# A change to a kernel

A Trainium2 kernel in raw Bass for eight cores. Each change is traced through the code before it is run; then its result is given, and at the end why.

## The inputs

From the reference program:

~~~python
kernel_name = 'mk_prb_d1_jaxref_2048_a8fe0f'
def setup_inputs(seed: int = 0):
    np.random.seed(seed)
    _w = jnp.asarray
    def _L0_attn_setup():
        import jax, jax.numpy as jnp
        import numpy as np
        D_MODEL = 2048
        N_HEADS = 16
        D_K = D_MODEL // N_HEADS
        EPS = 1e-06
        key = jax.random.key(seed)
        ks = jax.random.split(key, 9)
        s = 1.0 / np.sqrt(D_MODEL)
        return {'x': jax.random.normal(ks[0], (4, 4096, D_MODEL), dtype=jnp.float32), 'Wq': jax.random.normal(ks[1], (D_MODEL, D_MODEL), dtype=jnp.float32) * s, 'bq': jnp.zeros((D_MODEL,), dtype=jnp.float32), 'Wk': jax.random.normal(ks[2], (D_MODEL, D_MODEL), dtype=jnp.float32) * s, 'bk': jnp.zeros((D_MODEL,), dtype=jnp.float32), 'Wv': jax.random.normal(ks[3], (D_MODEL, D_MODEL), dtype=jnp.float32) * s, 'bv': jnp.zeros((D_MODEL,), dtype=jnp.float32), 'Wo': jax.random.normal(ks[4], (D_MODEL, D_MODEL), dtype=jnp.float32) * s, 'bo': jnp.zeros((D_MODEL,), dtype=jnp.float32)}
    _L0_attn_in = _L0_attn_setup()
    def _L0_ffn_setup():
        import jax, jax.numpy as jnp
        import numpy as np
        HIDDEN = 2048
        INTER = 5504
        LUT_SIZE = 16
        def _ghost_linear(x, idx, lut):
            w = lut[idx]
            return jnp.einsum('bsh,oh->bso', x, w)
        key = jax.random.key(seed)
        k_x, k_lut, k_g, k_u, k_d = jax.random.split(key, 5)
        x = jax.random.normal(k_x, (2, 4096, HIDDEN), dtype=jnp.float32)
        lut = jax.random.normal(k_lut, (LUT_SIZE,), dtype=jnp.float32) * 0.02
        gate_idx = jax.random.randint(k_g, (INTER, HIDDEN), 0, LUT_SIZE, dtype=jnp.int32)
        up_idx = jax.random.randint(k_u, (INTER, HIDDEN), 0, LUT_SIZE, dtype=jnp.int32)
        down_idx = jax.random.randint(k_d, (HIDDEN, INTER), 0, LUT_SIZE, dtype=jnp.int32)
        return {'x': x, 'lut': lut, 'gate_idx': gate_idx, 'up_idx': up_idx, 'down_idx': down_idx}
    _L0_ffn_in = _L0_ffn_setup()
    _d = {
        "L0_attn_x": _L0_attn_in["x"],
        "L0_attn_Wq": _L0_attn_in["Wq"],
        "L0_attn_bq": _L0_attn_in["bq"],
        "L0_attn_Wk": _L0_attn_in["Wk"],
        "L0_attn_bk": _L0_attn_in["bk"],
        "L0_attn_Wv": _L0_attn_in["Wv"],
        "L0_attn_bv": _L0_attn_in["bv"],
        "L0_attn_Wo": _L0_attn_in["Wo"],
        "L0_attn_bo": _L0_attn_in["bo"],
        "L0_ffn_lut": _L0_ffn_in["lut"],
        "L0_ffn_gate_idx": _L0_ffn_in["gate_idx"],
        "L0_ffn_up_idx": _L0_ffn_in["up_idx"],
        "L0_ffn_down_idx": _L0_ffn_in["down_idx"],
    }
    _x0 = _d["L0_attn_x"]
    _d["L0_attn_x"] = jax.random.normal(jax.random.fold_in(jax.random.key(seed), 1), (2, 4096, 2048), dtype=_x0.dtype)
    del _x0
    return _d
~~~

## The kernel

This version passes the check below. Parts that the changes do not touch are left out, as marked.

~~~python
import contextlib
import numpy as np
import ml_dtypes
import concourse.bass as bass
import concourse.mybir as mybir
from concourse.bass_utils import run_bass_kernel_spmd
F32 = mybir.dt.float32
BF16 = mybir.dt.bfloat16
I8 = mybir.dt.int8
I32 = mybir.dt.int32
U16 = mybir.dt.uint16
U8 = mybir.dt.uint8
AF = mybir.ActivationFunctionType
ALU = mybir.AluOpType
D = 2048
H = 16
S = 4096
T = 1024
NT = 32
OT = 8
DC = 16
IC = 43
NG = 2 * IC
NK = 3 * IC
NU = 4 * NT
NS = 3
WCH = 16
NW3 = 6
NVF = 6
LN_EPS = 1e-5
Z_EPS = 1e-6
def unit(u):
    if u < 32:
        return u % 8, u // 8
    return 8 + (u - 32) // 4, (u - 32) % 4
def first_unit(t):
    return t if t < OT else 32 + 4 * (t - OT)
def vec_pairs(k):
    if k < 56:
        return 0 if k % 8 in (0, 3, 6) else 1
    if k < 64:
        return 1
    if k < 96:
        return 2 if k % 4 == 3 else 1
    return 1 if k % 4 == 3 else 2
def act_planes(k):
    return 8 - vec_pairs(k)
def ring_no(k, i):
    return 7 * k + (i - 1, i, i if i < VEC2 else i + 1)[vec_pairs(k)]
def min_needs(k, m):
    return PL0[k] + (m + 2, m + 1, m + 1 if m < VEC2 else m)[vec_pairs(k)]
# ... lines 52 to 55 left out
PL_ALL = PL0[NK]
# ... lines 57 to 59 left out
def planes_by_unit():
    out, n = [], 2
    for u in range(NU):
        if u >= 5:
            n += 2 if u < 7 else (4 if u % 5 == 0 else 3)
        out.append(n)
    return out
KW = 8
PL_A = planes_by_unit()
PL_Q = [PL_A[-1] + 13 * (g + 1) // 8 for g in range(2 * H)]
KS = 0
while PL0[KS + 2] <= PL_Q[-1]:
    KS += 2
PL_G = [PL_Q[-1] + 6 * (ic + 1) + (ic + 1) // 8 for ic in range(IC)]
PL_D = [PL_G[-1] + 43 + 46 * q for q in range(4)]
NCH = WCH + IC
NEV = NCH - 8 - (WCH - 1) + 1
def tile_at(planes):
    return max(k for k in range(NK + 1) if PL0[k] <= planes)
PRE_K = [tile_at(PL_G[-1]) + d for d in (2, 9, 16, 23)]
KA = tile_at(PL_A[NU - 7]) + 2
KF = tile_at(PL_Q[20])
KACT = tile_at(PL_G[IC - 4])
def gi_sync(k):
    return k < KW + 2 or KA <= k < KS + 2
def gi_act(k):
    return k >= KACT
def gi_count(k):
    return sum(1 for i in range(k % 2, k + 1, 2) if gi_sync(i) == gi_sync(k) and gi_act(i) == gi_act(k))
OIC = 4
def build():
    nc = bass.Bass("TRN2", target_bir_lowering=False, dynamic_dma_scratch_size=4096)
    xb = nc.dram_tensor("xb", [S, D], F32, kind="ExternalInput").ap()
    wk = nc.dram_tensor("wk", [4, 128, DC * 512], F32, kind="ExternalInput").ap()
    wv = nc.dram_tensor("wv", [4, 128, DC * 512], F32, kind="ExternalInput").ap()
    wq = nc.dram_tensor("wq", [4, 128, DC * 512], F32, kind="ExternalInput").ap()
    wo = nc.dram_tensor("wo", [4, 128, WCH * 512], F32, kind="ExternalInput").ap()
    bk = nc.dram_tensor("bk", [1, D], F32, kind="ExternalInput").ap()
    bv = nc.dram_tensor("bv", [128, D], F32, kind="ExternalInput").ap()
    xt = nc.dram_tensor("xt", [NT - OT, 128, D], F32, kind="ExternalInput").ap()
    bq = nc.dram_tensor("bq", [128, H], F32, kind="ExternalInput").ap()
    bo = nc.dram_tensor("bo", [128, D], F32, kind="ExternalInput").ap()
    gidx = nc.dram_tensor("gidx", [NK, 128, 2 * D], I8, kind="ExternalInput").ap()
    lut16 = nc.dram_tensor("lut16", [1, 16], F32, kind="ExternalInput").ap()
    dkc = nc.dram_tensor("dkc", [128, NT], F32, kind="ExternalInput").ap()
    epr = nc.dram_tensor("epr", [1, T], F32, kind="ExternalInput").ap()
    eye_in = nc.dram_tensor("eye_in", [128, 128], BF16, kind="ExternalInput").ap()
    y = nc.dram_tensor("y", [T, D], F32, kind="ExternalOutput").ap()
    wh = nc.dram_tensor("wh", [NK, 128, D], BF16, kind="Internal").ap()
    mrow = nc.dram_tensor("mrow", [NT - OT, 128], F32, kind="Internal").ap()
    rd = nc.dram_tensor("rd", [H, T], F32, kind="Internal").ap()
    es = contextlib.ExitStack()
    with es:
        def sb(stack, name, shape, dt):
            return stack.enter_context(nc.sbuf_tensor(name, shape, dt))
        def ps(name, shape, dt):
            return es.enter_context(nc.psum_tensor(name, shape, dt))
        def sem(name):
            return es.enter_context(nc.semaphore(name))
# ... lines 119 to 141 left out
        ksum = sb(es, "ksum", [128, H], F32)
        hi = sb(es, "hi", [128, 8], F32)
        lo = sb(es, "lo", [128, 8], F32)
        swf = sb(es, "swf", [128, 8], F32)
        swi = sb(es, "swi", [128, 8], I32)
# ... lines 147 to 150 left out
        w3r = [sb(es, f"w3r{i}", [128, D], BF16) for i in range(NW3)]
        xoB = [sb(es, f"xo{i}", [128, 512], F32) for i in (4, 5, 6, 7)]
        gi = [sb(es, f"gi{i}", [128, 2 * D], I8) for i in range(2)]
        pln = [sb(es, f"pln{i}", [128, D], U16) for i in range(NS)]
# ... lines 155 to 186 left out
        QT = sb(esQ, "QT", [128, H, T], BF16)
# ... lines 188 to 203 left out
        esF = contextlib.ExitStack()
        hT = sb(esF, "hT", [128, IC, T], BF16)
        wo_s0 = sb(esF, "wo_s0", [128, 8, 512], BF16)
        sb(esF, "pad_f", [128, 1024], BF16)
# ... lines 208 to 216 left out
        wo_s2 = sb(esD, "wo_s2", [128, 8, 512], BF16)
        xo = [sb(esD, f"xo{i}", [128, 512], F32) for i in range(4)] + xoB
        esD.close()
        wos = [wo_s0, wo_s1, wo_s2]
        kvb = [ps(f"kvb{i}", [128, 512], F32) for i in range(5)]
        pp = [ps(f"pp{i}", [128, 512], F32) for i in range(2)]
        with nc.psum_tensor("ps_t", [128, 8, 128], BF16) as ps_t:
            pass
        ps_o = ps("ps_o", [128, 512], F32)
        bank = kvb + pp
# ... lines 227 to 231 left out
        ps_u = kvb[4][:].bitcast(BF16).rearrange("p (a b) -> p a b", a=8)
        dbank = [kvb[4], pp[0], pp[1], ps_o, kvb[0], kvb[1], kvb[2], kvb[3]]
        s_lut = sem("s_lut")
        s_eye = sem("s_eye")
# ... lines 236 to 298 left out
        s_ch = sem("s_ch")
        s_d = sem("s_d")
        s_xo = [sem(f"s_xo{i}") for i in range(8)]
        s_pre = [sem(f"s_pre{i}") for i in range(8)]
        s_ye = sem("s_ye")
        s_y = [sem(f"s_y{i}") for i in range(8)]
        def x_slot(t):
            return t % 4
        def x_round(t):
            return t // 4 + 1
        def xn_slot(t):
            return t % 3
        def xT(t, dc):
            if t < OT:
                return xown[:, dc, t * 128 : (t + 1) * 128]
            return xmid[t % 2][:, dc, :]
        def xT_half(t, g):
            return xown[:, g * 8 : (g + 1) * 8, t * 128 : (t + 1) * 128]
        def gi_sem(k):
            return (s_gia if gi_act(k) else s_gis if gi_sync(k) else s_gi)[k % 2]
        def dec_idx(eng, k):
            if k >= 2:
                eng.wait_ge(s_pl, PL0[k - 1])
                if vec_pairs(k - 2):
                    eng.wait_ge(s_mn, 7 * (k - 2) + (1, 1, VEC2 + 1)[vec_pairs(k - 2)])
            eng.dma_start(out=gi[k % 2][:], in_=gidx[k, :, :]).then_inc(gi_sem(k), 16)
        def dec_out(eng, k):
            eng.wait_ge(s_mn, 7 * (k + 1))
            eng.dma_start(out=wh[k, :, :], in_=wdec[k % 2][:].bitcast(BF16)).then_inc((s_whs if k < KS else s_wh)[k % 2], 16)
        def wh_done(eng, k):
            if k < KS:
                eng.wait_ge(s_whs[k % 2], 16 * (k // 2 + 1))
            else:
                eng.wait_ge(s_wh[k % 2], 16 * ((k - KS) // 2 + 1))
        rsc = []
        act_at = [0, 0]
        def dec_act(scalar, upto):
            while PL0[act_at[0]] + act_at[1] < min(upto, PL_ALL):
                k, i = act_at
                if i == 0:
                    scalar.wait_ge(s_e, k + 1)
                if i == 0 and vec_pairs(k) == 0:
                    if k >= 2:
                        wh_done(scalar, k - 2)
# ... lines 343 to 349 left out
                scalar.activation(out[:], gi[k % 2][:].bitcast(BF16), AF.Abs, bias=bi8[:, p : p + 1],
                                  scale=rsc[p]).then_inc(s_pl, 1)
                if i == 0 and k + 1 < NK and gi_act(k + 1):
                    dec_idx(scalar, k + 1)
                act_at[1] += 1
                if act_at[1] == act_planes(k):
                    act_at[0], act_at[1] = k + 1, 0
        def dec_code(vector, k):
            w32 = gi[k % 2][:].bitcast(I32)
            vector.wait_ge(gi_sem(k), 16 * gi_count(k))
            vector.tensor_scalar(w32, w32, 0x0E010E01, 0x30003000, ALU.bitwise_and,
                                 ALU.bitwise_or).then_inc(s_e, 1)
        def pair_no(k):
            return 2 * PAIR0[k]
        def pair_xor(vector, k, i, w):
            vector.tensor_scalar(w[:].bitcast(I32), gi[k % 2][:].bitcast(I32), swi[:, i : i + 1], None,
                                 ALU.bitwise_xor).then_inc(s_pr, 1)
        def pair_pick(vector, i, w):
            vector.tensor_scalar(w[:], w[:], hi[:, i : i + 1], lo[:, i : i + 1], ALU.mult,
                                 ALU.max).then_inc(s_pr, 1)
        dve_at = [0]
        def dec_dve(vector, upto):
            while dve_at[0] < 7 * NK:
                k, m = divmod(dve_at[0], 7)
                need = min_needs(k, m)
                if need > upto:
                    return
                v, nxt = vec_pairs(k), vec_pairs(k + 1) if k + 1 < NK else 0
                w2 = pln[(7 * k + VEC2) % NS]
                if not (v == 2 and m == VEC2):
                    vector.wait_ge(s_pl, need)
                if m == 0:
                    if v:
                        vector.wait_ge(s_pr, pair_no(k) + 2)
                elif m in (1, 3) or (m == 2 and v < 2):
                    vector.drain()
                else:
                    vector.wait_ge(s_mn, 7 * k + m)
                vector.tensor_tensor(wdec[k % 2][:], wdec[k % 2][:], pln[(7 * k + m) % NS][:],
                                     ALU.min).then_inc(s_mn, 1)
                if v == 2 and m == 1:
                    vector.wait_ge(s_mn, 7 * k + 1)
                    pair_xor(vector, k, 6, w2)
                elif v == 2 and m == 2:
                    vector.wait_ge(s_pr, pair_no(k) + 3)
                    pair_pick(vector, 6, w2)
                elif m == 3 and k + 1 < NK:
                    dec_code(vector, k + 1)
                elif m == 4 and nxt:
                    vector.wait_ge(s_e, k + 2)
                    if k >= 1:
                        wh_done(vector, k - 1)
                    pair_xor(vector, k + 1, 7, wdec[(k + 1) % 2])
                elif m == 5 and nxt:
                    vector.wait_ge(s_pr, pair_no(k + 1) + 1)
                    pair_pick(vector, 7, wdec[(k + 1) % 2])
                dve_at[0] += 1
        def ln_root(scalar, t):
            scalar.wait_ge(s_var, t + 1)
            scalar.activation(sdev[:], mv[:, 1:2], AF.Sqrt, bias=lneps[:, 0:1]).then_inc(s_sq, 1)
        def ln_stats(vector, t):
            x_t = xts[x_slot(t)]
            vector.wait_ge(s_x[x_slot(t)], 16 * x_round(t))
            for c in range(4):
                vector.bn_stats(st6[:, c, :], x_t[:, c * 512 : (c + 1) * 512])
            vector.drain()
            vector.bn_aggr(mv[:], st6[:])
            vector.drain().then_inc(s_var, 1)
# ... lines 418 to 426 left out
        def ln_norm_lead(vector, t):
            x_t, xn = xts[x_slot(t)], xns[xn_slot(t)]
            if t >= 3:
                vector.wait_ge(s_t, 2 * (t - 2))
            vector.tensor_scalar(xn[:, 0:1024], x_t[:, 0:1024], mv[:, 0:1], rstd[:, t % 2 : t % 2 + 1],
                                 ALU.subtract, ALU.mult).then_inc(s_n0, 1)
# ... lines 433 to 440 left out
        def own_evict_a(scalar, t):
            scalar.wait_ge(s_t, 2 * t + 1)
            scalar.copy(xT_half(t, 0), ps_t[:]).then_inc(s_xa, 1)
        def own_evict_b(vector, t):
            vector.wait_ge(s_t, 2 * t + 2)
            vector.tensor_copy(xT_half(t, 1), ps_u).then_inc(s_xb, 1)
        def bias_mm(tensor, j):
            tensor.matmul(kfirst_bank[j][:], ones_r[:], bk_rowb[:, j * 512 : (j + 1) * 512],
                          start=True, stop=True).then_inc(s_bp, 1)
        def bias_evict(scalar, j):
            scalar.wait_ge(s_bp, j + 1)
            scalar.copy(bk_bf[:, j * 512 : (j + 1) * 512], kfirst_bank[j][:]).then_inc(s_be, 1)
        def own_pe(tensor, t):
            xn = xns[xn_slot(t)]
            for g in range(2):
                tensor.wait_ge(s_n1 if g else s_n0, t + 1)
                if t:
                    tensor.wait_ge(s_xb if g else s_xa, t)
                for c in range(8):
                    dc = g * 8 + c
                    i = tensor.transpose((ps_u if g else ps_t)[:, c, :],
                                         xn[:, dc * 128 : (dc + 1) * 128], eye_sb[:])
                i.then_inc(s_t, 1)
        def mid_load_half(sync, p, g):
            if p == OT and g == 0:
                sync.wait_ge(s_t, 2 * 7)
            else:
                sync.wait_ge(s_hs, 2 * (p - OT) + g)
            sync.dma_start(out=xh[:], in_=xb[p * 128 : (p + 1) * 128,
                                             g * 1024 : (g + 1) * 1024]).then_inc(s_xh, 16)
        def mid_load_xt(sync, p):
            if p == OT:
                sync.wait_ge(s_n0, 5)
                sync.wait_ge(s_n1, 5)
            else:
                sync.wait_ge(s_xc, p - OT)
            sync.dma_start(out=xtf[:], in_=xt[p - OT, :, :]).then_inc(s_xt, 16)
        def mid_mean_out(sync, p):
            sync.wait_ge(s_var, p + 1)
            if p > OT:
                sync.wait_ge(s_md, 16 * (p - OT))
            sync.dma_start(out=mrw[:], in_=mv[:, 0:1]).then_inc(s_mo, 16)
        def mid_mean_row(sync, p):
            sync.wait_ge(s_mo, 16 * (p - OT + 1))
            sync.dma_start(out=mrow[p - OT : p - OT + 1, :], in_=mrw[:]).then_inc(s_md, 16)
        def mid_mean_in(sync, p):
            sync.wait_ge(s_md, 16 * (p - OT + 1))
            sync.dma_start(out=mb[:], in_=mrow[p - OT : p - OT + 1, :].to_broadcast([128, 128])).then_inc(s_mb, 16)
# ... lines 489 to 504 left out
        def mid_center(vector, p):
            vector.wait_ge(s_mb, 16 * (p - OT + 1))
            vector.wait_ge(s_xt, 16 * (p - OT + 1))
            if p >= OT + 2:
                vector.wait_ge(s_v, first_unit(p - 1))
            vector.tensor_tensor(xmid[p % 2][:], xtf[:], mb[:].unsqueeze(1).to_broadcast([128, DC, 128]),
                                 ALU.subtract).then_inc(s_xc, 1)
        def k_bank(u):
            return kfirst_bank[u] if u < 8 else kvbank[2 * (u - 8) % 3]
        def v_bank(u):
            return vfirst_bank[u] if u < 8 else kvbank[(2 * (u - 8) + 1) % 3]
        def k_buf(u):
            return kfirst[:, u, :] if u < 8 else kbuf[u % 2][:]
        def v_buf(u):
            return vfirst[:, u % NVF, :, :] if u < 8 else vbuf[u % 2][:]
        def k_first(tensor, u, c):
            if c == 0:
                if u < 4:
                    tensor.wait_ge(s_be, (1, 2, 3, 4)[u])
                elif u == 4:
                    tensor.wait_ge(s_sc8, 1)
                elif u == 5:
                    tensor.wait_ge(s_ke, 5)
                elif u > 5:
                    tensor.wait_ge(s_ve, (2, 5)[u - 6])
                tensor.wait_ge(s_xa, u + 1)
            elif c == 2:
                tensor.wait_ge(s_xb, u + 1)
            if u == 0:
                tensor.wait_ge(s_wk0[c], 16)
            for dc in range(4 * c, 4 * c + 4):
                i = tensor.matmul(k_bank(u)[:], xT(u, dc), wk_bf[:, 0, dc, :],
                                  start=(dc == 0), stop=(dc == DC - 1))
            if c == 3:
                i.then_inc(s_k, 1)
# ... lines 540 to 554 left out
        def k_mm(tensor, u):
            t, j = unit(u)
            if u > 8:
                tensor.wait_ge(s_ve, u - 1)
            if t >= OT and j == 0:
                tensor.wait_ge(s_xc, t - OT + 1)
            if t == 0 and j > 0:
                tensor.wait_ge(s_wk[j], 64)
            kb = k_bank(u)
# ... lines 564 to 567 left out
        def v_mm(tensor, u):
            t, j = unit(u)
            if t == 0 and j > 0:
                tensor.wait_ge(s_wv[j], 64)
            tensor.wait_ge(s_ke, u)
# ... lines 573 to 577 left out
        def buf_free(eng, u):
            if u >= 8:
                eng.wait_ge(s_kv, u - 1)
            elif u >= NVF:
                eng.wait_ge(s_kv, u - NVF + 1)
        def k_evict(vector, u):
# ... lines 584 to 587 left out
            if t < OT:
                vector.tensor_tensor(kd, k_bank(u)[:], bk_bf[:, j * 512 : (j + 1) * 512], ALU.add)
            else:
                vector.scalar_tensor_tensor(kd, k_bank(u)[:], mrs[:, t % 2 : t % 2 + 1],
                                            bk_bf[:, j * 512 : (j + 1) * 512], ALU.mult, ALU.add)
            if u < 32 or j < 2:
                vector.tensor_copy(vd[:, :, 128], dk_sb[:, t : t + 1].to_broadcast([128, 4]))
# ... lines 595 to 605 left out
        def kv_mm(tensor, u):
# ... lines 607 to 610 left out
            for h4 in range(4):
                h = 4 * j + h4
                st, sp = t == 0 and h in (0, 3, 6, 9, 12), t == NT - 1
                lhs = kb[:, h4 * 128 : (h4 + 1) * 128]
                if h < 15:
# ... lines 616 to 623 left out
        def kv_evict(vector, h):
            vector.scalar_tensor_tensor(
                KV_sb[:, h, 0:128], bv_sb[:, h * 128 : (h + 1) * 128], ksum[:, h : h + 1],
                kvb[h // 3][:, (h % 3) * 129 : (h % 3) * 129 + 128], ALU.mult, ALU.add)
        def kv_evict_last(vector):
            vector.scalar_tensor_tensor(KV_sb[:, 15, 0:125], bv_sb[:, 1920:2045], ksum[:, 15:16],
                                        kvb[0][:, 387:512], ALU.mult, ALU.add)
            vector.scalar_tensor_tensor(KV_sb[:, 15, 125:128], bv_sb[:, 2045:2048], ksum[:, 15:16],
                                        kvb[1][:, 387:390], ALU.mult, ALU.add)
            vector.memset(ksx[:], 0.0)
            vector.drain()
            vector.tensor_copy(ksx[:].rearrange("p (j i) c -> p j (i c)", j=4)[:, :, 0:100:33],
                               ksum[:].rearrange("p (j i) -> p j i", j=4))
        def keep_busy(tensor, n):
            for _ in range(n):
                tensor.matmul(kvb[1][:, 0:128], eye_sb[:], eye_sb[:], start=True, stop=True)
        def z_mm(tensor):
            for h2 in range(2):
                for i in range(4):
                    for j in range(4):
                        h = 4 * j + i
                        mm = tensor.matmul(obank[h2][32 * j : 32 * j + 32, :], ksx[:, h, :],
                                           QT[:, h, h2 * 512 : (h2 + 1) * 512],
                                           start=(i == 0), stop=(i == 3))
                mm.then_inc(s_z, 1)
        def z_inv(vector):
            vector.wait_ge(s_ep, 16)
            for h2 in range(2):
                vector.wait_ge(s_z, h2 + 1)
                vector.tensor_tensor(rz[:, h2 * 512 : (h2 + 1) * 512], obank[h2][:],
                                     rz[:, h2 * 512 : (h2 + 1) * 512], ALU.add)
            vector.drain()
            vector.reciprocal(rz[:], rz[:]).then_inc(s_rz, 1)
        def rz_out(sync):
            sync.wait_ge(s_rz, 1)
            for j in range(4):
                sync.dma_start(out=rd[4 * j : 4 * j + 4, :], in_=rz[32 * j : 32 * j + 4, :]).then_inc(s_rd, 16)
        def rb_in(sync, h):
            if h == 0:
                sync.wait_ge(s_rd, 64)
            elif h >= 2:
                sync.wait_ge(s_oe, 2 * h - 2)
            sync.dma_start(out=rb[h % 2][:], in_=rd[h : h + 1, :].to_broadcast([128, T])).then_inc(s_rb[h % 2], 16)
        def o_mm(tensor, g):
            h, h2 = divmod(g, 2)
            if g < 2:
                tensor.wait_ge(s_rz, 1)
            else:
                tensor.wait_ge(s_oe, g - 1)
            tensor.matmul(obank[h2][:], KV_sb[:, h, :], QT[:, h, h2 * 512 : (h2 + 1) * 512],
                          start=True, stop=True).then_inc(s_ot, 1)
        def o_norm(vector, g):
            h, h2 = divmod(g, 2)
            vector.wait_ge(s_ot, g + 1)
            vector.wait_ge(s_rb[h % 2], 16 * (h // 2 + 1))
            vector.tensor_tensor(OTs[:, h, h2 * 512 : (h2 + 1) * 512], obank[h2][:],
                                 rb[h % 2][:, h2 * 512 : (h2 + 1) * 512], ALU.mult).then_inc(s_oe, 1)
        def wo_free(n):
            return NEV * (n // 2) + 1 + n % 2
        def w3_wait(eng, n):
            q, ic = divmod(4 * n + 3, IC)
            if ic < IC - 8:
                eng.wait_ge(s_ch, NEV * q + ic + 3)
            else:
                eng.wait_ge(s_d, 8 * (q + 1))
        with nc.Block() as blk:
            @blk.sync
            def _(sync):
# ... lines 692 to 711 left out
                for u in range(4, NU):
# ... lines 713 to 715 left out
                    if u == 20:
                        mid_load_half(sync, OT, 0)
                        mid_load_xt(sync, OT)
                    if u >= 27 and p < NT:
                        if r == 0:
                            mid_mean_out(sync, p)
                            if p + 1 < NT:
                                mid_load_half(sync, p + 1, 0)
                            mid_mean_row(sync, p)
                        elif r == 1:
                            mid_mean_in(sync, p)
                        elif r == 3 and p + 1 < NT:
                            if u > 27:
                                mid_load_xt(sync, p + 1)
                            mid_load_half(sync, p + 1, 1)
                    if u == 124:
                        sync.wait_ge(s_xc, NT - OT)
                        sync.dma_start(out=bv_sb[:], in_=bv).then_inc(s_bv, 16)
                    while PL0[kd + 1] <= PL_A[u]:
                        if gi_sync(kd + 2):
                            dec_idx(sync, kd + 2)
                        dec_out(sync, kd)
                        kd += 1
                while kd < KS:
                    dec_idx(sync, kd + 2)
                    dec_out(sync, kd)
                    if kd == KF:
                        sync.wait_ge(s_kvs, 1)
                        sync.dma_start(out=rz[:], in_=epr.to_broadcast([128, T])).then_inc(s_ep, 16)
                        for k in range(3):
                            wh_done(sync, k)
                            sync.dma_start(out=wring[k][:], in_=wh[k, :, :]).then_inc(s_wr[k], 16)
                    kd += 1
                for k in range(3, NG):
                    wh_done(sync, k)
                    p = k - 3
                    if p % 2 == 0:
                        sync.wait_ge(s_g, 2 * (p // 2) + 2)
                    else:
                        sync.wait_ge(s_u, 2 * (p // 2) + 2)
                    sync.dma_start(out=wring[k % 3][:], in_=wh[k, :, :]).then_inc(s_wr[k % 3], 16)
                    if k == 7:
                        rz_out(sync)
                    elif k == 9:
                        rb_in(sync, 0)
                    elif k % 4 == 3 and 1 <= (k - 7) // 4 < H:
                        rb_in(sync, (k - 7) // 4)
                n3 = 0
                for q in range(4):
                    if q == 0:
                        sync.wait_ge(s_u, NG)
                        sync.wait_ge(s_h, NG)
                    for t in range(8):
                        if q > 0:
                            sync.wait_ge(s_y[t], 16 * q)
                        sync.dma_start(out=xo[t][:],
                                       in_=xb[t * 128 : (t + 1) * 128,
                                              q * 512 : (q + 1) * 512]).then_inc(s_xo[t], 16)
                    last = IC - 2 if q == 3 else NW3 + (q * IC + IC - 8 - 4) // 4
                    while n3 < last:
                        if n3 >= NW3:
                            w3_wait(sync, n3 - NW3)
                        k = NG + n3
                        wh_done(sync, k)
                        sync.dma_start(out=w3r[n3 % NW3][:],
                                       in_=wh[k, :, :]).then_inc(s_w3[n3 % NW3], 16)
                        n3 += 1
                    for t in range(8):
                        sync.wait_ge(s_ye, 8 * q + t + 1)
                        sync.dma_start(out=y[t * 128 : (t + 1) * 128, q * 512 : (q + 1) * 512],
                                       in_=xo[t][:]).then_inc(s_y[t], 16)
                for t in range(8):
                    sync.wait_ge(s_y[t], 16 * 4)
            @blk.gpsimd
            def _(gpsimd):
                gpsimd.memset(ones_r[:], 1.0)
                gpsimd.memset(lneps[:], LN_EPS)
                for i in range(8):
                    gpsimd.memset(ebase[:, i : i + 1], float(2.0 ** (38 - 4 * i)))
                gpsimd.drain().then_inc(s_cst, 1)
                gpsimd.wait_ge(s_lut, 16)
                for c in range(4):
                    gpsimd.dma_start(out=wk_bf[:, 0, 4 * c : 4 * c + 4, :],
                                     in_=wk[0, :, c * 2048 : (c + 1) * 2048]).then_inc(s_wk0[c], 16)
                for c in range(4):
                    gpsimd.dma_start(out=wv_bf[:, 0, 4 * c : 4 * c + 4, :],
                                     in_=wv[0, :, c * 2048 : (c + 1) * 2048]).then_inc(s_wv0[c], 16)
                for j in range(1, 4):
                    if j == 1:
                        gpsimd.wait_ge(s_x[1], 32)
                    elif j == 2:
                        gpsimd.wait_ge(s_n0, OT)
                        gpsimd.wait_ge(s_n1, OT)
                    else:
                        gpsimd.wait_ge(s_kv, 8)
                    for c in range(4):
                        gpsimd.dma_start(out=wk_bf[:, j, 4 * c : 4 * c + 4, :],
                                         in_=wk[j, :, c * 2048 : (c + 1) * 2048]).then_inc(s_wk[j], 16)
                    if j == 2:
                        gpsimd.wait_ge(s_t, 2 * OT)
                    for c in range(4):
                        gpsimd.dma_start(out=wv_bf[:, j, 4 * c : 4 * c + 4, :],
                                         in_=wv[j, :, c * 2048 : (c + 1) * 2048]).then_inc(s_wv[j], 16)
                kd = KW
                for u in range(8, NU):
                    if u >= 124:
                        j = u - 124
                        gpsimd.wait_ge(s_k, u + 1)
                        for c in range(4):
                            gpsimd.dma_start(out=wq_bf[:, j, 4 * c : 4 * c + 4, :],
                                             in_=wq[j, :, c * 2048 : (c + 1) * 2048]).then_inc(s_wq[j], 16)
                    while kd < KS and PL0[kd + 1] <= PL_A[u]:
                        if not gi_sync(kd + 2):
                            dec_idx(gpsimd, kd + 2)
                        kd += 1
                for k in range(KS, NK):
                    if not gi_act(k + 2):
                        dec_idx(gpsimd, k + 2)
                    if k < NK - 2:
                        dec_out(gpsimd, k)
                    c = k - tile_at(PL_G[36])
                    if 0 <= c < 4:
                        gpsimd.wait_ge(s_oe, 2 * H)
                        gpsimd.dma_start(out=wos[c // 2][:, c % 2 * 4 : c % 2 * 4 + 4, :],
                                         in_=wo[0, :, c * 2048 : (c + 1) * 2048]).then_inc(s_wos[c // 2], 16)
                    for q in range(4):
                        c = k - PRE_K[q]
                        if q < 3 and 0 <= c < 4:
                            s = 2 * (q + 1) + c // 2
                            if s == 2:
                                gpsimd.wait_ge(s_u, NG)
                            else:
                                gpsimd.wait_ge(s_ch, wo_free(s - 3))
                            gpsimd.dma_start(out=wos[s % 3][:, c % 2 * 4 : c % 2 * 4 + 4, :],
                                             in_=wo[q + 1, :, c * 2048 : (c + 1) * 2048]).then_inc(s_wos[s % 3], 16)
                        if PRE_K[q] <= k < PRE_K[q] + 4:
                            for t in (2 * (k - PRE_K[q]), 2 * (k - PRE_K[q]) + 1):
                                gpsimd.wait_ge(s_xo[t], 16 * (q + 1))
                                gpsimd.dma_start(out=xo[t][:], in_=bo[:, q * 512 : (q + 1) * 512],
                                                 accum_op=ALU.add).then_inc(s_pre[t], 16)
            @blk.scalar
            def _(scalar):
                for p in range(8):
                    rsc.append(scalar.alloc_register(f"rsc{p}"))
                scalar.wait_ge(s_lut, 16)
                scalar.copy(lut_b[:], lut_s[:]).then_inc(s_lb, 1)
                scalar.wait_ge(s_bk, 16)
                scalar.copy(bk_rowb[:], bk_row[:]).then_inc(s_br, 1)
                scalar.wait_ge(s_cst, 1)
                for t in range(4):
                    ln_root(scalar, t)
                    if t == 1:
                        bias_evict(scalar, 2)
                    ln_norm_act(scalar, t)
                    if t == 0:
                        bias_evict(scalar, 0)
                    own_evict_a(scalar, t)
                    if t < 2:
                        bias_evict(scalar, (1, 3)[t])
                scalar.wait_ge(s_sc8, 1)
                for p in range(8):
                    scalar.reg_load(rsc[p], sc8[0:1, p : p + 1].bitcast(I32))
                for t in (4, 5):
                    ln_root(scalar, t)
                    ln_norm_act(scalar, t)
                    own_evict_a(scalar, t)
                dec_act(scalar, PL_A[4])
                ln_root(scalar, 6)
                ln_norm_act(scalar, 6)
                for u in range(5):
                    v_evict(scalar, u)
                own_evict_a(scalar, 6)
                ln_root(scalar, 7)
                ln_norm_act(scalar, 7)
                v_evict(scalar, 5)
                dec_act(scalar, PL_A[5])
                own_evict_a(scalar, 7)
                v_evict(scalar, 6)
                dec_act(scalar, PL_A[7])
                v_evict(scalar, 7)
                for u in range(8, NU):
                    if u > 28 and u % 4 == 1 and u < NU - 4:
                        dec_act(scalar, PL_A[u - 1] + 1)
                        ln_root(scalar, OT + (u - 28) // 4)
                    dec_act(scalar, PL_A[u])
                    v_evict(scalar, u)
                dec_act(scalar, PL_Q[-1])
                for ic in range(IC):
                    for h2 in range(2):
                        dec_act(scalar, PL_G[ic] - (4, 2)[h2])
                        scalar.wait_ge(s_g, 2 * ic + h2 + 1)
                        if ic > 0:
                            scalar.wait_ge(s_h, 2 * ic + h2 - 1)
                        scalar.activation(silu[h2][:], bank[(4 * ic + h2) % 6][:],
                                          AF.Silu).then_inc(s_si, 1)
                    dec_act(scalar, PL_G[ic])
                dec_act(scalar, PL_ALL)
            @blk.vector
            def _(vector):
# ... lines 915 to 934 left out
                pr = patf[:].rearrange("p (a b) -> p a b", b=2)
                vector.tensor_tensor(sc8[:], pr[:, :, 0], pr[:, :, 1], ALU.add)
                vector.drain()
                vector.wait_ge(s_cst, 1)
                vector.scalar_tensor_tensor(bi8[:], sc8[:], -128.0, pr[:, :, 0], ALU.mult, ALU.subtract)
                vector.drain()
                vector.tensor_tensor(sc8[:], sc8[:], ebase[:], ALU.mult)
                vector.tensor_tensor(hi[:], pr[:, :, 0], pr[:, :, 1], ALU.max)
                vector.tensor_tensor(lo[:], pr[:, :, 0], pr[:, :, 1], ALU.min)
                vector.tensor_tensor(swf[:], pr[:, :, 0], pr[:, :, 1], ALU.is_gt)
                vector.drain()
# ... lines 946 to 969 left out
                ln_scale(vector, 6)
                ln_norm_lead(vector, 6)
                k_evict(vector, 5)
                own_evict_b(vector, 6)
                ln_stats(vector, 7)
                ln_scale(vector, 7)
                ln_norm_lead(vector, 7)
                dec_dve(vector, PL_A[4])
                k_evict(vector, 6)
                own_evict_b(vector, 7)
                dec_dve(vector, PL_A[5])
                k_evict(vector, 7)
                dec_dve(vector, PL_A[7])
                for u in range(8, NU):
                    p, r = OT + (u - 28) // 4, (u - 28) % 4
                    k_evict(vector, u)
                    dec_dve(vector, PL_A[u - 1] + 1)
                    if u >= 27 and r == 3 and p + 1 < NT:
                        mid_stats(vector, p + 1, 0)
                    elif u >= 28 and p < NT:
                        if r == 0:
                            mid_stats(vector, p, 1)
                        elif r == 1:
                            mid_scale(vector, p)
                        elif r == 2:
                            mid_center(vector, p)
                    dec_dve(vector, PL_A[u])
                vector.wait_ge(s_bq, 16)
                for g in range(2 * H):
                    h, h2 = divmod(g, 2)
                    vector.wait_ge(s_q, g + 1)
                    vector.tensor_scalar(QT[:, h, h2 * 512 : (h2 + 1) * 512], qbank[g % 3][:],
                                         bq_sb[:, h : h + 1], 0.0, ALU.add, ALU.max).then_inc(s_qe, 1)
                    if g == 0:
                        vector.wait_ge(s_kv, NU)
                        for b in range(5):
                            vector.tensor_copy(
                                ksum[:, 3 * b : 3 * b + 3],
                                kvb[b][:, 0:387].rearrange("p (a b) -> p a b", a=3)[:, :, 128])
                        vector.tensor_copy(ksum[:, 15:16], kvb[1][:, 390:391])
                        vector.drain()
                        vector.wait_ge(s_bv, 16)
                    elif g < 16:
                        kv_evict(vector, g - 1)
                    elif g == 16:
                        kv_evict_last(vector)
                        vector.drain().then_inc(s_kvs, 1)
                    dec_dve(vector, PL_Q[g])
                for ic in range(IC):
                    if ic == 2:
                        z_inv(vector)
                    for h2 in range(2):
                        dec_dve(vector, PL_G[ic] - (3, 1)[h2])
                        vector.wait_ge(s_si, 2 * ic + h2 + 1)
                        vector.wait_ge(s_u, 2 * ic + h2 + 1)
                        vector.tensor_tensor(hT[:, ic, h2 * 512 : (h2 + 1) * 512], silu[h2][:],
                                             bank[(4 * ic + 2 + h2) % 6][:], ALU.mult).then_inc(s_h, 1)
                    if OIC <= ic < OIC + 2 * H:
                        o_norm(vector, ic - OIC)
                for q in range(4):
                    dec_dve(vector, PL_D[q] if q < 3 else PL_ALL)
                    for t in range(8):
                        vector.wait_ge(s_d, 8 * q + t + 1)
                        vector.wait_ge(s_pre[t], 16 * (q + 1))
                        vector.tensor_tensor(xo[t][:], dbank[t][:], xo[t][:], ALU.add).then_inc(s_ye, 1)
                        if t % 2:
                            dec_dve(vector, min(PL_D[q] + t, PL_ALL))
            @blk.tensor
            def _(tensor):
                tensor.wait_ge(s_lb, 1)
                tensor.wait_ge(s_cst, 1)
                tensor.matmul(kvb[0][:, 0:16], ones_r[:], lut_b[:], start=True, stop=True).then_inc(s_lp, 1)
                tensor.wait_ge(s_eye, 16)
                keep_busy(tensor, 24)
                tensor.wait_ge(s_br, 1)
                for j in range(4):
                    bias_mm(tensor, j)
                own_pe(tensor, 0)
                keep_busy(tensor, 28)
                own_pe(tensor, 1)
                k_first(tensor, 0, 0)
                k_first(tensor, 1, 0)
                own_pe(tensor, 2)
                for u in (2, 0, 1):
                    k_first(tensor, u, 1 if u < 2 else 0)
                k_first(tensor, 2, 1)
                for u in range(3):
                    if u == 2:
                        own_pe(tensor, 3)
                    k_first(tensor, u, 2)
                for c in range(3):
                    k_first(tensor, 3, c)
                for u in range(4):
                    k_first(tensor, u, 3)
                for c in range(2):
                    for u in range(4):
                        v_first(tensor, u, c)
                own_pe(tensor, 4)
                v_first(tensor, 0, 2)
                v_first(tensor, 1, 2)
                for c in range(4):
                    k_first(tensor, 4, c)
                v_first(tensor, 2, 2)
                v_first(tensor, 3, 2)
                for c in range(3):
                    v_first(tensor, 4, c)
                own_pe(tensor, 5)
                for u in range(5):
                    v_first(tensor, u, 3)
                for c in range(4):
                    k_first(tensor, 5, c)
                own_pe(tensor, 6)
                for c in range(4):
                    v_first(tensor, 5, c)
                for u in range(3):
                    kv_mm(tensor, u)
                for c in range(4):
                    k_first(tensor, 6, c)
                own_pe(tensor, 7)
                kv_mm(tensor, 3)
                kv_mm(tensor, 4)
                for c in range(4):
                    v_first(tensor, 6, c)
                for c in range(4):
                    k_first(tensor, 7, c)
                kv_mm(tensor, 5)
                for c in range(4):
                    v_first(tensor, 7, c)
                kv_mm(tensor, 6)
                for u in range(8, NU):
                    k_mm(tensor, u)
                    v_mm(tensor, u)
                    kv_mm(tensor, u - 1)
                tensor.wait_ge(s_ve, NU - 1)
                for h in range(H):
                    j, c0 = h // 4, (h % 4) * 128
                    if h % 4 == 0:
                        tensor.wait_ge(s_wq[j], 64)
                    for h2 in range(2):
                        g = 2 * h + h2
                        if g == 1:
                            tensor.wait_ge(s_ke, NU)
                        elif g == 2:
                            tensor.wait_ge(s_ve, NU)
                        elif g >= 3:
                            tensor.wait_ge(s_qe, g - 2)
                        for dc in range(DC):
                            i = tensor.matmul(qbank[g % 3][:], wq_bf[:, j, dc, c0 : c0 + 128],
                                              xown[:, dc, h2 * 512 : (h2 + 1) * 512],
                                              start=(dc == 0), stop=(dc == DC - 1))
                        i.then_inc(s_q, 1)
                        if g == 0:
                            kv_mm(tensor, NU - 1)
                tensor.wait_ge(s_kvs, 1)
                for ic in range(IC):
                    for m in range(2):
                        k = 2 * ic + m
                        tensor.wait_ge(s_wr[k % 3], 16 * (k // 3 + 1))
                        for h2 in range(2):
                            g = 4 * ic + 2 * m + h2
                            if g == 5:
                                tensor.wait_ge(s_qe, 2 * H)
                            if g >= 6:
                                pic, r = divmod(g - 6, 4)
                                tensor.wait_ge(s_si if r < 2 else s_h, 2 * pic + r % 2 + 1)
                            for dc in range(DC):
                                i = tensor.matmul(bank[g % 6][:], wring[k % 3][:, dc * 128 : (dc + 1) * 128],
                                                  xown[:, dc, h2 * 512 : (h2 + 1) * 512],
                                                  start=(dc == 0), stop=(dc == DC - 1))
                            i.then_inc(s_u if m else s_g, 1)
                    if ic == 1:
                        z_mm(tensor)
                    elif OIC <= ic < OIC + 2 * H:
                        o_mm(tensor, ic - OIC)
                w3_seen = [-1]
                for q in range(4):
                    def mm(t, c):
                        if c < WCH:
                            s = 2 * q + c // 8
                            if c % 8 == 0:
                                tensor.wait_ge(s_wos[s % 3], 32 * (s // 3 + 1))
                            return tensor.matmul(dbank[t][:], OTs[:, c, t * 128 : (t + 1) * 128],
                                                 wos[s % 3][:, c % 8, :], start=(c == 0), stop=False,
                                                 skip_group_check=True)
                        ic = c - WCH
                        n3, r = divmod(q * IC + ic, 4)
                        k = NG + n3
                        direct = k >= NK - 2
                        if n3 > w3_seen[0]:
                            w3_seen[0] = n3
                            if direct:
                                tensor.wait_ge(s_mn, 7 * (k + 1))
                            else:
                                tensor.wait_ge(s_w3[n3 % NW3], 16 * (n3 // NW3 + 1))
                        w3 = wdec[k % 2][:].bitcast(BF16) if direct else w3r[n3 % NW3][:]
                        return tensor.matmul(dbank[t][:], hT[:, ic, t * 128 : (t + 1) * 128],
                                             w3[:, r * 512 : (r + 1) * 512],
                                             start=False, stop=(ic == IC - 1), skip_group_check=True)
                    for t in range(8):
                        if q == 0:
                            if t == 0:
                                tensor.wait_ge(s_oe, 2 * H)
                            if t in (0, 1, 6, 7):
                                tensor.wait_ge(s_h, NG - 3 + (0, 1, 0, 0, 0, 0, 2, 3)[t])
                            elif t in (4, 5):
                                tensor.wait_ge(s_si, NG - 5 + t)
                        else:
                            tensor.wait_ge(s_ye, 8 * (q - 1) + t + 1)
                        for c in range(8):
                            i = mm(t, c)
                    i.then_inc(s_ch, 1)
                    for c in range(8, NCH - 8):
                        for t in range(8):
                            i = mm(t, c)
                        if c >= WCH - 1:
                            i.then_inc(s_ch, 1)
                    c1 = NCH - 4 if q == 3 else NCH - 8
                    for c in range(NCH - 8, c1):
                        for t in range(8):
                            mm(t, c)
                    for t in range(8):
                        for c in range(c1, NCH):
                            i = mm(t, c)
                        i.then_inc(s_d, 1)
    return nc
_NC_CACHE = [None]
def kernel(L0_attn_x, L0_attn_Wq, L0_attn_bq, L0_attn_Wk, L0_attn_bk,
           L0_attn_Wv, L0_attn_bv, L0_attn_Wo, L0_attn_bo,
           L0_ffn_lut, L0_ffn_gate_idx, L0_ffn_up_idx, L0_ffn_down_idx):
    def f32(a):
        return np.ascontiguousarray(np.asarray(a, np.float32))
    def colblocks(w):
        wT = f32(np.asarray(w).T)
        return f32(wT.reshape(DC, 128, 4, 512).transpose(2, 1, 0, 3)).reshape(4, 128, DC * 512)
    def rows(b):
        return f32(np.broadcast_to(f32(b).reshape(1, D), (128, D)))
    x = f32(L0_attn_x)
    g_i = np.asarray(L0_ffn_gate_idx, np.int32).astype(np.int8)
    u_i = np.asarray(L0_ffn_up_idx, np.int32).astype(np.int8)
    d_i = np.asarray(L0_ffn_down_idx, np.int32).astype(np.int8)
    g1 = g_i.reshape(IC, 128, DC, 128).transpose(0, 3, 2, 1).reshape(IC, 128, D)
    g2 = u_i.reshape(IC, 128, DC, 128).transpose(0, 3, 2, 1).reshape(IC, 128, D)
    d3 = d_i.T.reshape(IC, 128, 4, 512).transpose(2, 0, 1, 3).reshape(IC, 4, 128, 512)
    d3 = d3.transpose(0, 2, 1, 3).reshape(IC, 128, D)
    gidx = np.empty((NK, 128, D), np.int8)
    gidx[0:NG:2] = g1
    gidx[1:NG:2] = g2
    gidx[NG:] = d3
    dec = np.exp(-np.arange(S, dtype=np.float64) / S).astype(np.float32)
    shared = {
        "wk": colblocks(L0_attn_Wk), "wv": colblocks(L0_attn_Wv),
        "wq": colblocks(L0_attn_Wq), "wo": colblocks(L0_attn_Wo),
        "bk": f32(L0_attn_bk).reshape(1, D), "bv": rows(L0_attn_bv), "bo": rows(L0_attn_bo),
        "bq": f32(f32(L0_attn_bq).reshape(H, 128).T),
        "gidx": np.repeat(gidx, 2, axis=2), "lut16": f32(L0_ffn_lut).reshape(1, 16),
        "eye_in": np.eye(128).astype(ml_dtypes.bfloat16),
    }
    if _NC_CACHE[0] is None:
        _NC_CACHE[0] = build()
    nc = _NC_CACHE[0]
    in_maps = []
    for c in range(8):
        b, q = c // 4, c % 4
        own = np.arange(q * T, (q + 1) * T)
        order = np.concatenate([own, np.arange(0, q * T), np.arange((q + 1) * T, S)])
        in_maps.append({
            "xb": np.ascontiguousarray(x[b][order]),
            "dkc": np.ascontiguousarray(dec[order].reshape(NT, 128).T),
            "xt": f32(x[b][order[T:]].reshape(NT - OT, 128, DC, 128).transpose(0, 3, 2, 1)).reshape(NT - OT, 128, D),
            "epr": f32(Z_EPS / dec[own]).reshape(1, T),
            **shared,
        })
    res = run_bass_kernel_spmd(nc, in_maps, core_ids=list(range(8)))
    out = np.empty((2, S, D), np.float32)
    for c in range(8):
        b, q = c // 4, c % 4
        out[b, q * T : (q + 1) * T] = np.asarray(res.results[c]["y"], np.float32)
    return out
~~~

## The check

Each version is built for the chip and then run in the instruction-level simulator with its race detector on. The run must end, and the outputs must be finite and agree with the reference within bounds. A version can fail by a data race, a semaphore race, a deadlock, NaN or inf, wrong values, a read of memory that it has not written, or a refusal by the build. The simulator fills memory that was never written with NaN and refuses most reads of bytes that still belong to an earlier tile. The race detector takes semaphore waits and drains, with what follows from them, as order. Queue order serves between TensorE's matmuls and transposes, except in the row-tile case below; on another engine it does not order a compute instruction's write after an earlier compute instruction's read, whatever the distance. It also counts as data races, when nothing orders them, two engines on one PSUM bank and 32-partition quadrant, reads included; two matmuls from different row tiles of one tiling mode into one bank and quadrant; and two Pool instructions in which different Q7 cores both read or both write the same 16 partitions, the cores being counted from each operand's start partition. A wait on an engine's compute instruction covers its earlier compute instructions. Most reads of SBUF or PSUM bytes last written under another tensor's name are refused, padding included.

## Change 1, to the kernel above

~~~diff
--- before.py
+++ after.py
@@ -782,10 +782,17 @@
                         n3 += 1
                     for t in range(8):
                         sync.wait_ge(s_ye, 8 * q + t + 1)
+                        if q == 3 and t == 7:
+                            sync.dma_start(out=y[t * 128 : (t + 1) * 128, 1536:1792],
+                                           in_=xo[t][:, 0:256]).then_inc(s_y[t], 16)
+                            sync.wait_ge(s_ye, 8 * q + t + 2)
+                            sync.dma_start(out=y[t * 128 : (t + 1) * 128, 1792:2048],
+                                           in_=xo[t][:, 256:512]).then_inc(s_y[t], 16)
+                            continue
                         sync.dma_start(out=y[t * 128 : (t + 1) * 128, q * 512 : (q + 1) * 512],
                                        in_=xo[t][:]).then_inc(s_y[t], 16)
                 for t in range(8):
-                    sync.wait_ge(s_y[t], 16 * 4)
+                    sync.wait_ge(s_y[t], 16 * (5 if t == 7 else 4))
             @blk.gpsimd
             def _(gpsimd):
                 gpsimd.memset(ones_r[:], 1.0)
@@ -1031,6 +1038,13 @@
                     for t in range(8):
                         vector.wait_ge(s_d, 8 * q + t + 1)
                         vector.wait_ge(s_pre[t], 16 * (q + 1))
+                        if q == 3 and t == 7:
+                            vector.tensor_tensor(xo[t][:, 0:256], dbank[t][:, 0:256], xo[t][:, 0:256],
+                                                 ALU.add).then_inc(s_ye, 1)
+                            vector.wait_ge(s_d, 8 * q + t + 2)
+                            vector.tensor_tensor(xo[t][:, 256:512], dbank[t][:, 256:512], xo[t][:, 256:512],
+                                                 ALU.add).then_inc(s_ye, 1)
+                            continue
                         vector.tensor_tensor(xo[t][:], dbank[t][:], xo[t][:], ALU.add).then_inc(s_ye, 1)
                         if t % 2:
                             dec_dve(vector, min(PL_D[q] + t, PL_ALL))
@@ -1047,12 +1061,15 @@
                 own_pe(tensor, 0)
                 keep_busy(tensor, 28)
                 own_pe(tensor, 1)
+                keep_busy(tensor, 12)
                 k_first(tensor, 0, 0)
                 k_first(tensor, 1, 0)
+                keep_busy(tensor, 28)
                 own_pe(tensor, 2)
-                for u in (2, 0, 1):
-                    k_first(tensor, u, 1 if u < 2 else 0)
-                k_first(tensor, 2, 1)
+                for u in range(2):
+                    k_first(tensor, u, 1)
+                for c in range(2):
+                    k_first(tensor, 2, c)
                 for u in range(3):
                     if u == 2:
                         own_pe(tensor, 3)
@@ -1143,7 +1160,7 @@
                         o_mm(tensor, ic - OIC)
                 w3_seen = [-1]
                 for q in range(4):
-                    def mm(t, c):
+                    def mm(t, c, lo=0, hi=512):
                         if c < WCH:
                             s = 2 * q + c // 8
                             if c % 8 == 0:
@@ -1162,8 +1179,8 @@
                             else:
                                 tensor.wait_ge(s_w3[n3 % NW3], 16 * (n3 // NW3 + 1))
                         w3 = wdec[k % 2][:].bitcast(BF16) if direct else w3r[n3 % NW3][:]
-                        return tensor.matmul(dbank[t][:], hT[:, ic, t * 128 : (t + 1) * 128],
-                                             w3[:, r * 512 : (r + 1) * 512],
+                        return tensor.matmul(dbank[t][:, lo:hi], hT[:, ic, t * 128 : (t + 1) * 128],
+                                             w3[:, r * 512 + lo : r * 512 + hi],
                                              start=False, stop=(ic == IC - 1), skip_group_check=True)
                     for t in range(8):
                         if q == 0:
@@ -1188,6 +1205,12 @@
                         for t in range(8):
                             mm(t, c)
                     for t in range(8):
+                        if q == 3 and t == 7:
+                            for lo in (0, 256):
+                                for c in range(c1, NCH):
+                                    i = mm(t, c, lo, lo + 256)
+                                i.then_inc(s_d, 1)
+                            continue
                         for c in range(c1, NCH):
                             i = mm(t, c)
                         i.then_inc(s_d, 1)
~~~

### Trace

1. The diff, hunk by hunk.
   - Sync: for q=3, t=7 the store of xo[7] becomes two 256-column stores. The second follows a wait on s_ye 33, and the final s_y[7] wait becomes 80.
   - Vector: for q=3, t=7 the add becomes two half-width adds on dbank[7] and xo[7]. A wait for one more s_d lies between them, and `continue` skips the trailing dec_dve.
   - Tensor, start: keep_busy(12) and keep_busy(28) are added, writing kvb[1][:, 0:128]. Chunks k_first(0,1) and k_first(1,1) now precede k_first(2,0).
   - Tensor, mm: parameters lo and hi select output columns and w3 columns.
   - Tensor, tail: for q=3, t=7 the chunks c1..NCH-1 run twice, once for columns 0:256 and once for 256:512, with an s_d increment after each.

2. Sync counts. Vector's s_ye reaches 24 after q=0..2, 31 after t=6 of q=3, then 32 and 33. Sync waits `8 * q + t + 1` = 32, stores columns 1536:1792 from xo[7][:, 0:256], waits for 33, and stores 1792:2048 from 256:512. Together these cover the 512 columns of quarter 3. For s_y[7], q=0..2 give 48, and the wait before the q=3 load asks for exactly 48, when only those three stores have been issued. The two last stores bring it to 80. They share one semaphore while in flight, but the only later wait asks for the full 80, so a partial mix of their increments cannot satisfy it. The other t still end at 64.

3. Vector counts. s_d comes from tensor: 24 after q=2, 31 after t=6 of q=3, then 32 and 33. Vector waits for 32 before the first add and `8 * q + t + 2` = 33 before the second. Earlier s_d waits, in `w3_wait`, use 8(q+1), and s_d grows in order on TensorE, so they keep their meaning. The s_pre[7] wait at 64 stands before both adds, so the bo accumulation has landed in xo[7]. The skipped call would be dec_dve(min(PL_D[3]+7, PL_ALL)), but dec_dve(vector, PL_ALL) already ran at the head of q=3, so nothing is lost. The two adds touch disjoint columns of xo[7].

4. Do the names lo and hi break the SBUF tensors `lo` and `hi` used by pair_pick? The loop variable `lo` is local to the tensor block's function, and mm takes both as parameters. pair_pick resolves them in build's scope, where neither is reassigned. Calls without the arguments get 0 and 512, giving the old slices.

5. Does keep_busy damage open groups at the start? Its matmuls have start=True on kvb[1], and the Trainium skill's PSUM page says such a matmul clears the written bits of the whole bank on its quadrants. With keep_busy(28), groups k_first(0,·) and k_first(1,·) are open in kfirst_bank[0] and kfirst_bank[1]. The definition of kfirst_bank is left out. The printed order constrains it: bias_mm fills kfirst_bank[0..3], then own_pe(0) runs and the existing keep_busy(28) writes kvb[1]. The only waits between are s_n0 and s_n1 at 1, while bias_evict(1) runs on ScalarE after own_evict_a(0). That reader would collide with keep_busy if kfirst_bank[1] were kvb[1]. The same goes for bank 0, whose bias_evict(0) comes after ln_norm_act(0) with no order towards the later keep_busy on TensorE printed. Since the earlier version passes the race check, the two open banks are not kvb[1]. ps_u sits in kvb[4], and ps_t lies outside kvb. Nothing printed reads kvb[1] between the start and these calls.

6. Can the reordered chunks block? After own_pe(2), k_first(0,1) waits only for s_wk0[1] at 16, a DMA issued by gpsimd after s_lut. k_first(1,1) has no wait. k_first(2,0) waits for s_be 3 and s_xa 3. The bias evicts 0, 2 and 1 precede own_evict_a(1) or follow own_evict_a(0) on ScalarE, and s_xa 3 needs s_t 5, which own_pe(2) has already supplied. Each bank still gets chunk 0 before chunk 1, so start precedes the rest and no cycle forms.

7. The tail on TensorE. For q=3, c1 = NCH-4 = 55 and NCH = 59. At t=7 the first pass issues c=55..58 into dbank[7][:, 0:256] and increments s_d to 32. The second pass issues c=55..58 into dbank[7][:, 256:512] and increments it to 33. With c=58, ic=42, n3=42 or below and r up to 3, the w3 slice is r*512+256 : r*512+512, at most 2048, so it is in bounds. The `direct` case is already waited for, since w3_seen has advanced. Each column gets each of the last four chunks once, and start=False adds onto the earlier partial sums, so the arithmetic is right.

8. dbank[7] is kvb[3], a [128, 512] F32 tensor: 2 KiB, one bank over all four quadrants. Who is on that bank after s_d = 32? Vector passes its wait and issues `vector.tensor_tensor(xo[t][:, 0:256], dbank[t][:, 0:256], ...)`, a read of kvb[3]. Tensor goes straight from the 32nd increment into four matmuls writing kvb[3][:, 256:512].

9. Does anything order the two? The second pass's matmuls call mm, whose only waits for these chunks are for w3 (s_mn or s_w3), already seen. No wait on s_ye 32 stands before them. Vector's first add waits only for s_d 32, which covers the first pass; s_d 33 is waited for after that add. So the read is unordered against those four writes. The columns are disjoint, but the PSUM page says that TensorE writing and VectorE reading one bank and quadrant at once is a collision whichever addresses are touched. Splitting by column therefore does not separate them.

10. The rest of the tail. The second add is ordered after all matmuls by s_d 33. For t=0..6, each add reads its own bank, finished by its s_d. Bank kvb[2] (t=6) is not written again. The one exposed pair is the first half-add against the second half's matmuls.

11. Weighing. The early reordering, counts, names and stores all close. The fault is in the last tile of q=3: VectorE reads bank kvb[3] while TensorE writes its other half, with no semaphore between, on every schedule by the order rules. The numbers themselves could still come out right in a simulator, so the forecast is a report of a PSUM bank conflict rather than wrong values.

Verdict before the run: it fails with a data race (chance of passing: 4 in 100).

### Result

The version failed with a data race.

~~~text
PsumBankConflict: PSUM bank conflict (core 0): DVE READ(kvb3) and the earlier PE WRITE(kvb3) both use PSUM bank 3, partitions 0-31, and nothing orders them: the earlier instruction is PE instruction #10085 and engine DVE is only synchronized with PE instructions through #10081.
Prior Instruction I-20962 :  PE Matmult out=[dt.float32@kvb3_set+256:[[512, 128], [1, 256]]] in=[dt.bfloat16@wdec0_set+1792:[[2048, 128], [1, 256]], dt.bfloat16@hT_set+43904:[[44032, 128], [1, 128]]] start_tensor_calc=False stop_tensor_calc=True tile_size=(128, 128) tile_position=(0, 0)  update:S[s_d]++1
Current Instruction I-9815 : DVE TensorTensor out=[dt.float32@xo7_set:[[512, 128], [1, 256]]] in=[dt.float32@kvb3_set:[[512, 128], [1, 256]], dt.float32@xo7_set:[[512, 128], [1, 256]]] op=AluOpType.add  update:S[s_ye]++1
~~~

## Trying a fix

Steps 8 and 9 found this. PE #10082 to #10085 are the second pass into kvb3 at +256; DVE I-9815, the first half add, is ordered only through #10081, the increment of s_d to 32. The second pass needs another bank, free once s_ye reaches 25.

~~~diff
--- before.py
+++ after.py
@@ -1040,8 +1040,8 @@
                         vector.wait_ge(s_pre[t], 16 * (q + 1))
                         if q == 3 and t == 7:
-                            vector.tensor_tensor(xo[t][:, 0:256], dbank[t][:, 0:256], xo[t][:, 0:256],
-                                                 ALU.add).then_inc(s_ye, 1)
+                            vector.tensor_tensor(xo[t][:], dbank[t][:], xo[t][:], ALU.add).then_inc(s_ye, 1)
+                            vector.wait_ge(s_ye, 8 * q + t + 1)
                             vector.wait_ge(s_d, 8 * q + t + 2)
-                            vector.tensor_tensor(xo[t][:, 256:512], dbank[t][:, 256:512], xo[t][:, 256:512],
+                            vector.tensor_tensor(xo[t][:, 256:512], dbank[0][:, 256:512], xo[t][:, 256:512],
                                                  ALU.add).then_inc(s_ye, 1)
                             continue
@@ -1180,7 +1180,8 @@
                                 tensor.wait_ge(s_w3[n3 % NW3], 16 * (n3 // NW3 + 1))
                         w3 = wdec[k % 2][:].bitcast(BF16) if direct else w3r[n3 % NW3][:]
-                        return tensor.matmul(dbank[t][:, lo:hi], hT[:, ic, t * 128 : (t + 1) * 128],
+                        return tensor.matmul(dbank[0 if lo else t][:, lo:hi], hT[:, ic, t * 128 : (t + 1) * 128],
                                              w3[:, r * 512 + lo : r * 512 + hi],
-                                             start=False, stop=(ic == IC - 1), skip_group_check=True)
+                                             start=(lo > 0 and ic == IC - 4), stop=(ic == IC - 1),
+                                             skip_group_check=True)
                     for t in range(8):
                         if q == 0:
@@ -1208,4 +1209,6 @@
                         if q == 3 and t == 7:
                             for lo in (0, 256):
+                                if lo:
+                                    tensor.wait_ge(s_ye, 8 * q + 1)
                                 for c in range(c1, NCH):
                                     i = mm(t, c, lo, lo + 256)
~~~

The last four chunks of columns 256:512 now build a fresh sum in dbank[0], after its t = 0 add has released it. The first add takes the earlier partial sum from dbank[7]; the second adds the rest, ordered by s_ye 32 and s_d 33. Counts are unchanged, and s_ye 25 does not depend on t = 7, so no cycle forms. The main risk is a check on reading columns whose group had no stop; left-out bank tables weigh less. Chance of passing: 90 in 100.

The patched version passed the check.

The pass confirms that a second bank and `s_ye` 25 separate the engines, and that no check objects to the unstopped group; it was not run on a chip. It cures the fault and keeps the overlap and both half stores. It gives up the half-width first add: columns 256:512 are added twice. By the order rules, moving the `s_d` 33 wait before the first half add would also do, giving up the overlap with the matmuls; that was not run.

## Why change 1 failed

The deciding rule is in the check's statement and the Trainium skill's PSUM page: two engines on one bank and quadrant conflict even at disjoint columns. Before the change, the single `s_d` increment of t = 7 followed the last write to the bank, and the single add waited for it.

A chip is exposed too: the page measures a TensorE write against a VectorE read as status 1004 with wrong read data. Whether these short streams overlap there is not run.

The trace in hindsight. The trace's forecast was right, and steps 8 and 9 decided it.

Recounted for the change: `s_d` and `s_ye` end at 33, `s_y[7]` at 48+32 = 80, c1 = 55, n3 = 171 // 4 = 42 with r = 3. The patched version keeps these counts.

Step 5 rested on `kfirst_bank`, which is left out, and inferred its banks from the passing kernel's race check. The patched version keeps the added `keep_busy` calls and the reordered `k_first` chunks, so for the simulator its pass settles that doubt and step 6, along with the half stores of step 2. Step 3's remark on disjoint adds no longer describes the patched version: its adds overlap on columns 256:512 of `xo[7]`, and the new `s_ye` 32 wait orders them.

To carry over. When a PSUM tile's last accumulation is split by columns so that an evacuation can start early, check whether the remaining matmuls write the same bank and quadrants as the first read. Disjoint columns do not separate the engines: the read waits for the bank's last write, or the remaining matmuls wait for the read, or they go to another bank that is already free.
